# A change to a kernel

A Trainium2 kernel in raw Bass. Each change is traced through the code before it is run; then its result is given, and at the end why.

## The inputs

From the reference program:

~~~python
kernel_name = 'mk_adaln_attn_ffn_d2_seqx_r4_74af43'
~~~

The reference program's inputs, by name, type and shape:

~~~text
x: float32 [4, 512, 512]
fside_BxSxS_0: float32 [4, 512, 512]
cond_512: float32 [4, 128]
L0_cond_w: float32 [512]
L0_cond_u: float32 [512]
L0_attn_in_proj_w: float32 [2320, 512]
L0_attn_conv_w: float32 [1280, 4]
L0_attn_conv_b: float32 [1280]
L0_attn_dt_bias: float32 [16]
L0_attn_A_log: float32 [16]
L0_attn_D_skip: float32 [16]
L0_attn_norm_w: float32 [1024]
L0_attn_out_proj_w: float32 [512, 1024]
L0_cond2_w: float32 [512]
L0_cond2_u: float32 [512]
L0_ffn_gate_w: float32 [8, 512]
L0_ffn_gate_b: float32 [8]
L0_ffn_w1: float32 [8, 1024, 512]
L0_ffn_b1: float32 [8, 1024]
L0_ffn_w2: float32 [8, 512, 512]
L0_ffn_b2: float32 [8, 512]
L1_cond_w: float32 [512]
L1_cond_u: float32 [512]
L1_attn_w_q: float32 [512, 2048]
L1_attn_w_kv: float32 [512, 1024]
L1_attn_w_dense: float32 [2048, 512]
L1_cond2_w: float32 [512]
L1_cond2_u: float32 [512]
L1_ffn_gate_w: float32 [1408, 512]
L1_ffn_up_w: float32 [1408, 512]
L1_ffn_down_w: float32 [512, 1408]
L1_ffn_gate_s: float32 [1408]
L1_ffn_up_s: float32 [1408]
L1_ffn_down_s: float32 [512]
~~~

## The kernel

This version passes the check below. Parts that the changes do not touch are left out, as marked.

~~~python
from contextlib import ExitStack
import numpy as np
import concourse.bass as bass
from concourse import mybir
F32, F32R, BF16, I32 = mybir.dt.float32, mybir.dt.float32r, mybir.dt.bfloat16, mybir.dt.int32
ALU, ACT, AX = mybir.AluOpType, mybir.ActivationFunctionType, mybir.AxisListType
P = 128
BATCH, T, C = 4, 512, 512
KC = C // P
TB = T // P
N_GATES = 4
TILES = BATCH * KC
EXP30 = float(np.exp(np.float32(30.0)))
# ... lines 14 to 20 left out
E, I_MOE = 8, 512
M_PIECES, M_PIECE = 3, KC * I_MOE
MOE_W = M_PIECES * M_PIECE
TOKENS = BATCH * T
NT = TOKENS // P
NBLK = (2 * TOKENS + E * (P - 1)) // P
# ... lines 27 to 55 left out
G_ATT = G_MOE + NBLK // MOE_BLOCKS + 1
# ... lines 57 to 63 left out
def network(nc, xT, fT, condT, cols_d, rows_d, w_in_d, w_out_d, moe_d, gw_d, bias_d, rc_d, att_d, ffn_d, outT):
    g_dram = nc.dram_tensor("gates", (N_GATES * TILES, P, T), F32, kind="Internal").ap()
    u_dram = nc.dram_tensor("u_tok", (TOKENS, C), F32, kind="Internal").ap()
    y_dram = nc.dram_tensor("y_slot", (NBLK * P, C), F32, kind="Internal").ap()
# ... lines 68 to 70 left out
    with ctx:
        def sem(name):
            return ctx.enter_context(nc.semaphore(name))
        def sb(name, shape, dt=F32, stack=ctx):
            return stack.enter_context(nc.sbuf_tensor(name, shape, dt))
        XT = sb("XT", [P, KC, BATCH * T])
# ... lines 77 to 83 left out
        gw = sb("gw", [P, KC, E])
# ... lines 85 to 97 left out
        bank = [ctx.enter_context(nc.psum_tensor(f"bank{i}", [P, 512], F32)) for i in range(8)]
# ... lines 99 to 138 left out
        tx_moe = xdt[:, 0:2, :].rearrange("p a (h t) -> p (a h) t", h=2)
        with ExitStack() as s:
            m_stage = sb("m_stage", [P, MOE_W], F32, s)
            mw = sb("mw", [P, 2, 2, MOE_W], F32R, s)
            ug = sb("ug", [P, 3, C], F32, s)
# ... lines 144 to 152 left out
            sel_e = sb("sel_e", [P, 3, P], F32R, s)
            row_e = sb("row_e", [P, 1], F32, s)
            exp_of = sb("exp_of", [P, NBLK + 1], F32, s)
            idx = sb("idx", [P, NBLK], I32, s)
            idx_now = sb("idx_now", [P, 3], I32, s)
            tab = sb("tab", [P, 3, NBLK + 1], I32, s)
# ... lines 159 to 165 stand in the diff
            mx8 = sb("mx8", [P, NT, 8], F32, s)
            r4 = sb("r4", [P, 2, NT], F32, s)
            nb = sb("nb", [P, 3, E], F32, s)
            posf = sb("posf", [P, 3, 2, NT], F32, s)
            etab = sb("etab", [P, 3, NBLK + 1], F32, s)
            ecmp = sb("ecmp", [P, NBLK + 1, E], F32, s)
            idx_f = sb("idx_f", [P, NBLK], F32, s)
            with ExitStack() as s2:
                ut = sb("ut", [P, 4, C], F32, s2)
            with ExitStack() as s2:
                oh_r = sb("oh_r", [P, 2 * NT, P], BF16, s2)
                oh_j = sb("oh_j", [P, 2 * NT, NBLK], F32, s2)
                oh_v = sb("oh_v", [P, 2 * NT, 2, NBLK], BF16, s2)
# ... lines 179 to 225 left out
        gm_fetched, x_tanh, u_ready = sem("gm_fetched"), sem("x_tanh"), sem("u_ready")
        g_fetched = [sem(f"g_fetched{b}") for b in range(BATCH)]
        u_hi_ready, u_split = sem("u_hi_ready"), sem("u_split")
        dve_step = sem("dve_step")
        dt_raw, dt_abs, dt_exp, dA_ready = sem("dt_raw"), sem("dt_abs"), sem("dt_exp"), sem("dA_ready")
        proj_done, tap0, conv_tapped, conv_tanh, act_ready = (
            sem("proj_done"), sem("tap0"), sem("conv_tapped"), sem("conv_tanh"), sem("act_ready"))
        cs_done, cs_neg, w_exp, ct_hi, ct_ready = sem("cs_done"), sem("cs_neg"), sem("w_exp"), sem("ct_hi"), sem("ct_ready")
        x_transposed, xdt_done, bc_done, bc_copied = sem("x_transposed"), sem("xdt_done"), sem("bc_done"), sem("bc_copied")
        s_done, state_done = sem("s_done"), sem("state_done")
        z_done, z_tanh, zs_done = sem("z_done"), sem("z_tanh"), sem("zs_done")
        r_done, l_done, m_ready, yy_done, y_done = sem("r_done"), sem("l_done"), sem("m_ready"), sem("yy_done"), sem("y_done")
# ... lines 238 to 249 stand in the diff
        y_stored = [sem(f"y_stored{i}") for i in range(2)]
        tu_done, bu_hi_ready, bu_split, g_done, l2_done, m_tanh, m_act, y_ready, ty_done, by_hi_ready, y_split, dn_done, out_copied = (
            sem("tu_done"), sem("bu_hi_ready"), sem("bu_split"), sem("g_done"), sem("l2_done"), sem("m_tanh"), sem("m_act"),
            sem("y_ready"), sem("ty_done"), sem("by_hi_ready"), sem("y_split"), sem("dn_done"), sem("out_copied"))
        og_in = [sem(f"og_in{i}") for i in range(2)]
        cb_first, cb_sum, cb_T, cb_done = sem("cb_first"), sem("cb_sum"), sem("cb_T"), sem("cb_done")
# ... lines 256 to 266 left out
        fw_hi_ready, fw_split = sem("fw_hi_ready"), sem("fw_split")
        f_up, f_tanh, f_lin, f_used, f_yready, f_hi_ready, f_split, f_down, fx_acc = (
            sem("f_up"), sem("f_tanh"), sem("f_lin"), sem("f_used"), sem("f_yready"), sem("f_hi_ready"), sem("f_split"),
            sem("f_down"), sem("fx_acc"))
        stored = sem("stored")
        FIRST, FIRST_DMA = 1, 16
# ... lines 273 to 279 stand in the diff
        FG, FU, FD = bank[0:2], bank[2:4], bank[4:8]
        S_AT = [(2, 256, 256), (2, 0, 256), (1, 0, 384), (0, 0, 512)]
        PR_AT = [0, 128, 384, 768]
        def tok(b):
            return bass.ds(b * T, T)
# ... lines 285 to 303 left out
        def finish(sp, s, count, per):
            n = 0
            for b in range(BATCH):
                sp.wait_ge(s, count - per * (BATCH - 1 - b))
                sp.dma_start(o_view[:, :, b * T:(b + 1) * T], XT[:, :, b * T:(b + 1) * T]).then_inc(stored, 16)
# ... lines 309 to 346 left out
        def att_lo(eng, ops, n, part):
            eng.wait_ge(aw_hi_ready[part], n)
            o = slice(*PART[part])
            ops.tensor_tensor(aw_lo[:, o], aw_in[:, o], aw_hi[:, o].bitcast(F32), ALU.subtract).then_inc(aw_split[part], 1)
# ... lines 351 to 397 left out
        def gate_inverse(eng, k, s, half=None):
# ... lines 399 to 402 left out
            else:
                o = slice(half * (T // 2), (half + 1) * (T // 2))
# ... lines 405 to 422 left out
        def gate_result(eng, k, s):
# ... lines 424 to 426 left out
            mult(d1, r, d1, ALU.mult)
            mult(d0, r, d0, ALU.mult)
            eng.drain()
            mult(v0, v0, d1, ALU.mult).then_inc(g_pool, 1)
            mult(v1, v1, d0, ALU.mult).then_inc(g_pool, 1)
# ... lines 432 to 451 stand in the diff
            return trip + G_MOE, LATE
        def pre_buf(i):
            return xdt[:, i // 2, (i % 2) * T:(i % 2 + 1) * T]
        pre_v, pre_ek = ([pre_buf(i + o) for i in range(KC)] for o in (0, KC))
        pre_eu = [state[:, i // 2, (i % 2) * T:(i % 2 + 1) * T] for i in range(KC)]
        block = ctx.enter_context(nc.Block())
        @block.sync
        def _(sp):
# ... lines 460 to 464 left out
            sp.dma_start(gw[:], gw_d).then_inc(loaded, 16)
# ... lines 466 to 469 left out
            for b in range(BATCH):
                sp.dma_start(XT[:, :, b * T:(b + 1) * T], x_view[:, :, b * T:(b + 1) * T]).then_inc(x_loaded, 16)
            def gates(b, last):
# ... lines 473 to 483 left out
                else:
                    for nxt in range(BATCH):
                        fetch_gate(1, nxt, uf1[:, nxt], g_fetched[nxt])
                    g_store(sp, G_MOE - 1, 0)
            def fetch_gate(layer, b, dst, fetched):
                first = TILES * layer + b * KC
                pairs = (first + KC - G_VEC) // 2
                if layer < 2:
# ... lines 492 to 501 left out
            sp.wait_ge(x_added, KC * BATCH)
# ... lines 503 to 505 left out
                sp.dma_start(bias_f[32 * h:32 * h + E, :], bias_d).then_inc(loaded, 16)
            def stage(e):
                for p in range(M_PIECES):
                    if not isinstance(e, int):
                        sp.wait_ge(w_split, M_PIECES * (e - 1) + p + 1)
# ... lines 511 to 519 stand in the diff
                stage(e)
            sp.wait_ge(dn_done, FIRST + NBLK)
            for i in range(2):
                sp.wait_ge(y_stored[i], FIRST_DMA + 16 * ((NBLK + 1 - i) // 2))
            def att_load(g, part):
                src = att_d[g] if isinstance(g, int) else att_d[bass.ds(g, 1)].rearrange("o p w -> (o p) w")
                o = slice(*PART[part])
                sp.dma_start(aw_in[:, o], src[:, o]).then_inc(a_staged[part], 16)
            for b in range(BATCH):
                fetch_gate(2, b, u_g[:, :, b * T:(b + 1) * T], g_fetched[b])
# ... lines 530 to 547 left out
            for b in range(BATCH):
# ... lines 549 to 551 left out
                fetch_gate(3, b, u_g[:, :, b * T:(b + 1) * T], g_fetched[b])
# ... lines 553 to 561 left out
        def _(pool):
# ... lines 563 to 586 left out
                    gate_add(pool, k, s, t)
                gate_den_product(pool, k, s)
                gate_result(pool, k, s)
            with pool.Fori(0, G_MOE // 2) as two:
                for s in range(2):
                    pair_gate(two * 2 + s, s)
# ... lines 593 to 602 stand in the diff
                nc.gpsimd.tensor_copy(idx_now[:, q:q + 1], idx[:, bass.ds(j, 1)])
                pool.drain()
                nc.gpsimd.indirect_dma_start(ug[:, q, :], None, u_dram, bass.IndirectOffsetOnAxis(
                    ap=idx_now[:, q:q + 1], axis=0)).then_inc(gathered[q], 16)
            pool.wait_ge(route_vec, IDX_READY)
            for i in range(4):
# ... lines 609 to 611 left out
            with pool.Fori(0, NBLK // MOE_BLOCKS) as trip:
# ... lines 613 to 635 left out
            def first_outputs():
                pool.wait_ge(dn_done, FIRST + NBLK)
                for i in range(2):
                    pool.wait_ge(y_stored[i], FIRST_DMA + 16 * ((NBLK + 1 - i) // 2))
                for a in range(TB):
                    gather_out(a)
            tail = moe_pair(NBLK // MOE_BLOCKS)
# ... lines 643 to 665 left out
        def _(act):
# ... lines 667 to 675 left out
            A(dec0[:], dec0[:], ACT.Exp, scale=-1.0).then_inc(setup_act, 1)
            A(a_neg[:], rows[:, HEADS_M:2 * HEADS_M], ACT.Exp).then_inc(setup_act, 1)
            act.wait_ge(setup_mm, 1)
            A(tf[:], bank[0][:, 0:BATCH], ACT.Tanh, scale=0.5).then_inc(setup_act, 1)
# ... lines 680 to 690 left out
            def tanh_x(k, b, dst, reused):
                if reused is not None:
                    act.wait_ge(u_ready, FIRST + reused)
                A(dst, XT[:, :, tok(b)], ACT.Tanh, scale=0.5).then_inc(x_tanh, 1)
            act.wait_ge(pre_in, 16 * KC + 16)
            for j in range(XC):
                A(w_out[:, j, :], w_out[:, j, :], ACT.Copy, scale=col("norm_w", j)).then_inc(setup_act, 1)
            act.wait_ge(x_loaded, 16 * BATCH)
            tanh_x(0, 0, txm, None)
            with act.Fori(0, BATCH) as b:
                act.wait_ge(dt_abs, b + 1)
                A(d_e[:], d_a[:], ACT.Exp, scale=-1.0).then_inc(dt_exp, 1)
                def first_tap(q, ch):
# ... lines 704 to 706 left out
                    A(acc[q % 2], PJ[q % 2][:], ACT.Identity, bias=col("conv_b", ch),
                      scale=col("conv_w", 4 * ch + 3)).then_inc(tap0, 1)
                def conv_sig(q):
# ... lines 710 to 712 left out
                    A(cth[q % 2], acc[q % 2], ACT.Tanh).then_inc(conv_tanh, 1)
                for q, ch in enumerate(CONV_ORDER):
# ... lines 715 to 723 left out
                    if q == 5:
# ... lines 725 to 727 left out
                        A(csT[0:HEADS_M, :], EB[0:HEADS_M, :], ACT.Copy).then_inc(ct_hi, 1)
                conv_sig(N_CONV - 1)
                for tb in range(TB):
                    act.wait_ge(bc_done, TB * b + tb + 1)
                    A(b_tok[:, tb, :], SM[:, 192:320], ACT.Copy).then_inc(bc_copied, 1)
                    A(cb[:, tb, :], SM[:, 320:448], ACT.Copy).then_inc(bc_copied, 1)
# ... lines 734 to 741 left out
                for j in range(PAIRS):
# ... lines 743 to 753 left out
                    A(tz[:, j % 2, :], PJ[j % 2][:], ACT.Tanh, scale=0.5).then_inc(z_tanh, 1)
# ... lines 755 to 763 left out
                square(PAIRS - 1)
                act.wait_ge(ssq_done, PAIRS * (b + 1))
                A(e2[:], SM[:], ACT.Sqrt, scale=1.0 / D_IN, bias=eps_c[:]).then_inc(rms_done, 1)
                with act.If(b < BATCH - 1):
                    tanh_x(b + 1, (b + 1) % BATCH, txm, b + 1)
                with act.If(b == BATCH - 1):
# ... lines 770 to 777 stand in the diff
            A(ex[:], lg[:], ACT.Exp).then_inc(lg_exp, 1)
            def up_tanh(j, q):
                act.wait_ge(g_done, j + 1)
                if not (isinstance(j, int) and j == 0):
                    act.wait_ge(y_ready, j)
                A(m_t[:], UG[q][:], ACT.Tanh, scale=0.851).then_inc(m_tanh, 1)
            def u_hi_copy(j):
                act.wait_ge(tu_done, j + 1)
                A(bu_hi[:].rearrange("p k t -> p (k t)"), TP[:], ACT.Copy).then_inc(bu_hi_ready, 1)
            def split_hi(e, slot):
                for p in range(M_PIECES):
                    act.wait_ge(m_staged[p], 16 * (e + 1))
                    o = slice(p * M_PIECE, (p + 1) * M_PIECE)
                    act.wait_ge(masks_ready, N_MASKS)
                    dst = mw[:, slot, 0, o] if isinstance(slot, int) else mw[:, bass.ds(slot, 1), 0, o].rearrange("p o w -> p (o w)")
                    A(dst, m_stage[:, o], ACT.Copy).then_inc(mw_hi_ready, 1)
            def block_act(pair, h, q, flags, last):
# ... lines 795 to 798 left out
                A(by_hi[:].rearrange("p k t -> p (k t)"), TP[:], ACT.Copy).then_inc(by_hi_ready, 1)
# ... lines 800 to 813 left out
                A(m_o[:, o, :], DN[:], ACT.Copy, scale=0.5).then_inc(out_copied, 1)
# ... lines 815 to 822 left out
            act.wait_ge(route_vec, IDX_READY)
            act.wait_ge(route_vec, TAB_READY)
# ... lines 825 to 829 left out
            with act.Fori(0, NBLK // 6) as pair:
                for h in range(2):
                    flags = [act.value_load(tab[0:1, 2, bass.ds(pair * 6 + (3 * h + q), 1)], min_val=0, max_val=1) for q in range(3)]
                    for q in range(3):
                        block_act(pair, h, q, flags, False)
            flags = [act.value_load(tab[0:1, 2, NBLK - 3 + q:NBLK - 2 + q], min_val=0, max_val=1) for q in range(2)]
# ... lines 836 to 842 stand in the diff
                    act.wait_ge(cb_done, TB * (b + 1))
                A(u_in[:, :, tok(b % BATCH)], XT[:, :, tok(b % BATCH)], ACT.Tanh, scale=0.5).then_inc(x_tanh, 1)
                act.wait_ge(u_ready, FIRST + k + 1)
                act.wait_ge(masks_ready, N_MASKS)
                A(u_hi[:, :, tok(b % BATCH)], u_in[:, :, tok(b % BATCH)], ACT.Copy).then_inc(u_hi_ready, 1)
            def att_hi(n, part):
                act.wait_ge(a_staged[part], 16 * n)
                o = slice(*PART[part])
                A(aw_hi[:, o], aw_in[:, o], ACT.Copy).then_inc(aw_hi_ready[part], 1)
            def k_hi_copy(i):
# ... lines 853 to 855 left out
                A(k_hi[:], PP[KV_BANK][:], ACT.Copy).then_inc(k_hi_ready, 1)
            def vt_copy(i):
                act.wait_ge(v_done, i + 1)
                A(vT[:], PP[KV_BANK][:], ACT.Copy).then_inc(vt_copied, 1)
            def v_hi_copy(i):
                act.wait_ge(vt_done, i + 1)
                A(v_hi[:], TT_[0][:].rearrange("p (a d) -> p a d", a=TB), ACT.Copy).then_inc(v_hi_ready, 1)
            def q_hi_copy(i, h):
                act.wait_ge(q_done, HPG * i + h + 1)
                A(q_hi[:, h % 2, :], PP[Q_BANK[h]][:], ACT.Copy).then_inc(q_hi_ready, 1)
            def probs_exp(i, h):
# ... lines 867 to 869 left out
                for qb in range(TB):
                    bk, c0, _ = S_AT[qb]
                    w = (qb + 1) * P
                    A(probs[:, h % 2, PR_AT[qb]:PR_AT[qb] + w], S_[bk][:, c0:c0 + w], ACT.Exp,
                      bias=nmx[:, h % 2, qb:qb + 1], scale=SCALE,
                      accum_out=rsum[:, h % 2, qb:qb + 1]).then_inc(exp_done, 1)
            def pt_hi_copy(i, h):
                for r, (bk, w, c0) in enumerate(T_GROUP):
                    act.wait_ge(t_done, 3 * (HPG * i + h) + r + 1)
                    A(pt_hi[:, c0:c0 + w], TT_[bk][:, 0:w], ACT.Copy).then_inc(pt_hi_ready, 1)
            def ctx_hi(i, h):
                act.wait_ge(c_done, FIRST + HPG * i + h + 1)
                A(cx_hi[:, h, :], PP[C_BANK[h]][:], ACT.Copy).then_inc(c_hi_ready, 1)
# ... lines 883 to 950 left out
            def ffn_hi(s, par, uses, free):
# ... lines 952 to 954 left out
                A(fw_hi[:, par, :], f_stage[:, par, :], ACT.Copy).then_inc(fw_hi_ready, 1)
            def ffn_y(s, b):
# ... lines 957 to 961 left out
                A(f_t[:], FG[b % 2][:], ACT.Tanh, scale=f_sc[:, 0:1]).then_inc(f_tanh, 1)
                A(f_u[:], FU[b % 2][:], ACT.Copy, scale=f_sc[:, 1:2]).then_inc(f_lin, 1)
                act.wait_ge(f_yready, FIRST + k + 1)
                A(f_hi[:, b % 2, :], f_y[:], ACT.Copy).then_inc(f_hi_ready, 1)
# ... lines 966 to 982 left out
        def _(dve):
            dve.sem_inc(ob_read, KC)
            for counted in (u_ready, fw_split, f_split, pt_split, ax_acc, f_yready, fx_acc):
# ... lines 986 to 1048 left out
            def gated(k, u, tx, fetched, n):
                dve.wait_ge(x_tanh, k + 1)
                dve.wait_ge(fetched, 16 * n)
                V.scalar_tensor_tensor(u, tx, 1.0, u, ALU.add, ALU.mult).then_inc(u_ready, 1)
# ... lines 1053 to 1055 left out
            def moe_input(b):
                gated(BATCH + b, uf1[:, b].rearrange("p k t -> p (k t)"), tx_moe.rearrange("p k t -> p (k t)"), g_fetched[b], 1)
            mamba_input(0)
            inverse((0, 0))
            with dve.Fori(0, BATCH) as b:
# ... lines 1061 to 1104 left out
                for q, ch in enumerate(CONV_ORDER):
# ... lines 1106 to 1113 left out
                    if q == 6:
# ... lines 1115 to 1117 left out
                        V.tensor_tensor(csT[32:32 + HEADS_M, :], EB[0:HEADS_M, :], csT[0:HEADS_M, :].bitcast(F32),
                                        ALU.subtract).then_inc(ct_ready, 1)
# ... lines 1120 to 1133 left out
                def state_sum(tb):
                    dve.wait_ge(s_done, (TB - 1) * b + tb + 1)
                    for half in range(2):
                        o = slice(half * 512, half * 512 + 512)
# ... lines 1138 to 1151 left out
                for tb in range(TB):
# ... lines 1153 to 1155 left out
                    for dst, factor in ((xdt2[:, :], dts), (xdt[:, tb, :], dt_t)):
                        if factor is dts and tb == TB - 1:
                            continue
                        for half in range(2):
                            o = slice(half * 512, half * 512 + 512)
# ... lines 1161 to 1219 left out
                dve.wait_ge(rms_done, b + 1)
# ... lines 1221 to 1223 left out
                with dve.If(b == BATCH - 1):
                    for nxt in range(BATCH - 1):
                        moe_input(nxt)
                dens(fourth)
                step.wait()
                for m in range(KC):
# ... lines 1230 to 1234 left out
                    V.tensor_tensor(XT[:, m, tok(b)], XT[:, m, tok(b)], tz[:, m % 2, :], ALU.add).then_inc(x_added, 1)
                assert step.n == DVE_MAMBA, step.n
            def flat(t_):
                return t_.rearrange("p k t -> p (k t)")
            route = Steps(dve, dve_step)
            route.base = DVE_MAMBA * BATCH
            def rconst(name, n, at=0):
                return rc[:, RC[name] + at:RC[name] + at + n]
# ... lines 1243 to 1249 stand in the diff
                    dve.wait_ge(loaded, 64 + 48)
                    each(V.tensor_scalar(bias_f[:, 2 * I_MOE:], bias_f[:, 2 * I_MOE:], 2.0, None, ALU.mult))
                    each(V.tensor_copy(bias_r[:], bias_f[:]))
                    route.inc(V.tensor_tensor(bias_r[32:32 + E, :], bias_f[32:32 + E, :], bias_r[32:32 + E, :].bitcast(F32), ALU.subtract))
            wide = [P, NT, E]
            dve.wait_ge(route_mm, LGP_DONE)
            gb = rows[:, 2 * HEADS_M:2 * HEADS_M + E].unsqueeze(1).to_broadcast(wide)
            each(V.tensor_tensor(lg[:], LGP[:, 0:NT * E].rearrange("p (a e) -> p a e", a=NT), gb, ALU.add))
# ... lines 1258 to 1262 left out
            each(V.tensor_tensor(eq[:], lg[:], m2, ALU.is_equal))
            V.tensor_tensor(lg[:], lg[:], mx8[:, :, 0:1].to_broadcast(wide), ALU.subtract).then_inc(route_vec, 1)
            rst = rconst("rst", NT * E)
            route.inc(V.tensor_reduce(r4[:, 0, :], gt[:], AX.X, ALU.add))
            each(V.tensor_tensor_scan(pre[:].rearrange("p a e -> p (a e)"), rst, eq[:].rearrange("p a e -> p (a e)"), 0.0,
                                      ALU.mult, ALU.add))
            each(V.tensor_scalar(r4[:, 0, :], r4[:, 0, :], -1.0, 2.0, ALU.mult, ALU.add))
            each(V.tensor_tensor(pre[:], pre[:], r4[:, 0, :].unsqueeze(2).to_broadcast(wide), ALU.is_le))
            each(V.tensor_tensor(eq[:], eq[:], pre[:], ALU.mult))
            V.tensor_tensor(gt[:], gt[:], eq[:], ALU.add).then_inc(route_vec, 1)
            dve.wait_ge(route_vec, MASK_READY)
# ... lines 1274 to 1276 left out
            each(V.tensor_tensor(wx[:], ex[:], gt[:], ALU.mult))
            route.inc(V.scalar_tensor_tensor(sel1[:], pre[:], 1.5, gt[:], ALU.is_lt, ALU.mult))
            each(V.tensor_reduce(r4[:, 0, :], wx[:], AX.X, ALU.add))
            route.inc(V.tensor_tensor(sel2[:], gt[:], sel1[:], ALU.subtract))
            each(V.reciprocal(r4[:, 1, :], r4[:, 0, :]))
            dve.wait_ge(route_mm, PREFIX_DONE)
            each(V.tensor_copy(excl[:].rearrange("p a e -> p (a e)").rearrange("p (e a) -> p e a", e=E),
                               LGP[:, 256:384].rearrange("p (a e) -> p e a", a=NT)))
            each(V.tensor_tensor_scan(incl[:].rearrange("p a e -> p (a e)"), rconst("rst2", NT * E),
# ... lines 1286 to 1288 left out
            route.inc(V.tensor_tensor(excl[:], incl[:], excl[:], ALU.subtract))
            cmp_ = rtmp[:].rearrange("p a e -> p (a e)").rearrange("p (e a) -> p e a", e=E)
            each(V.tensor_tensor(cmp_, by_e[:, :, NT - 1:NT].to_broadcast([P, E, NT]),
                                 rconst("full", NT).unsqueeze(1).to_broadcast([P, E, NT]), ALU.is_gt))
            each(V.tensor_reduce(nb[:, 0, :], cmp_, AX.X, ALU.add))
            each(V.tensor_tensor_scan(nb[:, 1, :], ones[:, 0:E], nb[:, 0, :], 0.0, ALU.mult, ALU.add))
            each(V.tensor_tensor(nb[:, 2, :], nb[:, 1, :], nb[:, 0, :], ALU.subtract))
            route.inc(V.tensor_tensor(posm[:], LGP[:, 128:256].rearrange("p (a e) -> p a e", a=NT),
                                      ex_e.rearrange("p e a -> p a e"), ALU.add))
            each(V.tensor_scalar(nb[:, 2, :], nb[:, 2, :], float(P), None, ALU.mult))
            each(V.tensor_tensor(posm[:], posm[:], nb[:, 2, :].unsqueeze(1).to_broadcast(wide), ALU.add))
            for k, sel in enumerate((sel1, sel2)):
                each(V.tensor_tensor(rtmp[:], sel[:], posm[:], ALU.mult))
                each(V.tensor_reduce(posf[:, 0, k, :], rtmp[:], AX.X, ALU.add))
            each(V.tensor_scalar(posf[:, 1], posf[:, 0], 63.5, 1.0 / P, ALU.subtract, ALU.mult))
            each(V.tensor_scalar(posf[:, 1], posf[:, 1], ROUND, ROUND, ALU.add, ALU.subtract))
            each(V.scalar_tensor_tensor(posf[:, 2], posf[:, 1], -float(P), posf[:, 0], ALU.mult, ALU.add))
            def choices(i, n):
                return posf[:, i].rearrange("p k a -> p (k a)").unsqueeze(2).to_broadcast([P, 2 * NT, n])
            dve.wait_ge(route_mm, U_DONE)
# ... lines 1309 to 1312 left out
            each(V.tensor_tensor(oh_j[:], choices(1, NBLK), rconst("iota", NBLK).unsqueeze(1).to_broadcast([P, 2 * NT, NBLK]),
                                 ALU.is_equal))
            route.inc(V.tensor_tensor(oh_v[:, :, 0, :], oh_j[:], rconst("blk", 2 * NT).unsqueeze(2).to_broadcast([P, 2 * NT, NBLK]),
                                      ALU.mult))
            V.tensor_scalar(oh_v[:, :, 1, :], oh_j[:], rconst("place", 1), None, ALU.mult).then_inc(route_vec, 1)
            each(V.tensor_tensor(ecmp[:], nb[:, 1, :].unsqueeze(1).to_broadcast([P, NBLK + 1, E]),
                                 rconst("iota", NBLK + 1).unsqueeze(2).to_broadcast([P, NBLK + 1, E]), ALU.is_le))
            each(V.tensor_reduce(etab[:, 0, :], ecmp[:], AX.X, ALU.add))
# ... lines 1321 to 1326 stand in the diff
            route.inc(V.tensor_copy(row_e[:], rconst("row", 1)))
            V.tensor_copy(tab[:], etab[:]).then_inc(route_vec, 1)
            route.inc(V.tensor_copy(pos_i[:], posf[:, 0]))
            each(V.tensor_tensor(wx[:], wx[:], r4[:, 1, :].unsqueeze(2).to_broadcast(wide), ALU.mult))
# ... lines 1331 to 1344 stand in the diff
                              for i in range(2))
                    V.tensor_tensor(lo, m_stage[:, o], hi.bitcast(F32), ALU.subtract).then_inc(w_split, 1)
            def select(j, q):
                if not (isinstance(j, int) and j < 3):
                    dve.wait_ge(dn_done, FIRST + j - 2)
# ... lines 1350 to 1358 left out
            def u_lo_split(j):
                dve.wait_ge(bu_hi_ready, j + 1)
                V.tensor_tensor(flat(bu_lo[:]), TP[:], flat(bu_hi[:]).bitcast(F32), ALU.subtract).then_inc(bu_split, 1)
            def block_dve(pair, h, q, flags, last):
                j = pair * 6 + (3 * h + q)
                dve.wait_ge(by_hi_ready, j + 1)
                V.tensor_tensor(flat(by_lo[:]), TP[:], flat(by_hi[:]).bitcast(F32), ALU.subtract).then_inc(y_split, 1)
# ... lines 1366 to 1368 left out
                if not (last and q == 2):
                    with dve.If(flags[q] != 0):
                        e = dve.value_load(tab[0:1, 1, j + 1:j + 2] if last else tab[0:1, 1, bass.ds(j + 1, 1)], min_val=1, max_val=E - 1)
                        split_lo(e, e % 2)
# ... lines 1373 to 1378 left out
                    scans((k, s), 0)
                elif (h, q) == (0, 1):
                    scans((k, s), 1)
                elif (h, q) == (0, 2):
                    inverse((k, s))
# ... lines 1384 to 1392 stand in the diff
            clamp(moe_pair(0), 0)
            clamp(moe_pair(0), 1)
            with dve.Fori(0, NBLK // 6) as pair:
                for h in range(2):
                    flags = [dve.value_load(tab[0:1, 2, bass.ds(pair * 6 + (3 * h + q), 1)], min_val=0, max_val=1) for q in range(3)]
                    for q in range(3):
                        block_dve(pair, h, q, flags, False)
            flags = [dve.value_load(tab[0:1, 2, NBLK - 3 + q:NBLK - 2 + q], min_val=0, max_val=1) for q in range(2)]
            for q in range(3):
                block_dve(NBLK // 6, 0, q, flags, True)
# ... lines 1403 to 1409 left out
                                       ALU.add).then_inc(cb_sum, 1)
            def combine(b, tb):
                a = b * TB + tb
                dve.wait_ge(cb_T, a + 1)
                xa_ = XT[:, :, bass.ds(a % NT * P, P)]
# ... lines 1415 to 1426 stand in the diff
                V.tensor_tensor(k_lo[:], PP[KV_BANK][:], k_hi[:].bitcast(F32), ALU.subtract).then_inc(k_split, 1)
            def v_lo_split(i):
                dve.wait_ge(v_hi_ready, i + 1)
                V.tensor_tensor(v_lo[:], TT_[0][:].rearrange("p (a d) -> p a d", a=TB), v_hi[:].bitcast(F32),
                                ALU.subtract).then_inc(v_split, 1)
            def q_lo_split(i, h):
                dve.wait_ge(q_hi_ready, HPG * i + h + 1)
                V.tensor_tensor(q_lo[:, h % 2, :], PP[Q_BANK[h]][:], q_hi[:, h % 2, :].bitcast(F32),
                                ALU.subtract).then_inc(q_split, 1)
# ... lines 1436 to 1451 left out
            def pt_lo_split(i, h, groups):
                for r in groups:
                    bk, w, c0 = T_GROUP[r]
                    dve.wait_ge(pt_hi_ready, 3 * (HPG * i + h) + r + 1)
                    V.tensor_tensor(pt_lo[:, c0:c0 + w], TT_[bk][:, 0:w], pt_hi[:, c0:c0 + w].bitcast(F32),
                                    ALU.subtract).then_inc(pt_split, 1)
            def ctx_lo(i, h):
                dve.wait_ge(c_hi_ready, HPG * i + h + 1)
                V.tensor_tensor(cx_lo[:, h, :], PP[C_BANK[h]][:], cx_hi[:, h, :].bitcast(F32),
                                ALU.subtract).then_inc(c_split, 1)
            def dense_add(i, m):
                dve.wait_ge(dense_done, KC * i + m + 1)
                xm = XT[:, m, tok(i % BATCH)]
# ... lines 1465 to 1570 left out
            def ffn_lo(s, par):
                dve.wait_ge(fw_hi_ready, s + 1)
                V.tensor_tensor(fw_lo[:, par, :], f_stage[:, par, :], fw_hi[:, par, :].bitcast(F32),
                                ALU.subtract).then_inc(fw_split, 1)
            def ffn_y(s, b):
# ... lines 1576 to 1582 left out
                V.tensor_tensor(f_lo[:, b % 2, :], f_y[:], f_hi[:, b % 2, :].bitcast(F32), ALU.subtract).then_inc(f_split, 1)
            def ffn_add(s, b):
                for m in range(KC):
                    dve.wait_ge(f_down, FIRST + KC * (s * BATCH + b) + m + 1)
                    xm = XT[:, m, b * T:(b + 1) * T]
# ... lines 1588 to 1614 left out
        def _(pe):
            for counted in (z_done, dn_done, c_done, f_down):
                pe.sem_inc(counted, FIRST)
            M = nc.tensor.matmul
            pe.wait_ge(masks_ready, N_MASKS)
            pe.wait_ge(loaded, 64)
            M(bank[0][:, 0:BATCH], ones[:], condT_s[:], start=True, stop=True).then_inc(setup_mm, 1)
            pe.wait_ge(w_loaded, 16)
            with pe.Fori(0, BATCH) as b:
                pe.wait_ge(u_ready, FIRST + b + 1)
                for tb in range(TB):
                    for k in range(KC):
                        mm = M(SM[:, tb * HEADS_M:(tb + 1) * HEADS_M], um[:, k, tb * P:(tb + 1) * P], w_in[:, k, DT_COL:IN_COLS],
                               start=(k == 0), stop=(k == KC - 1))
                mm.then_inc(dt_raw, 1)
                def project(dst, c0):
                    for k in range(KC):
                        mm = M(dst[:], w_in[:, k, c0:c0 + P], um[:, k, :], start=(k == 0), stop=(k == KC - 1))
                    return mm
                for q, ch in enumerate(CONV_ORDER):
# ... lines 1635 to 1639 left out
                    if q == 3:
                        pe.wait_ge(dA_ready, b + 1)
                        M(SM[:, 64:64 + NB], tri[:], d_A[:], start=True, stop=True)
                        M(SM[:, 128:128 + NB], ones[:], d_A[:], start=True, stop=True)
                        for tb in range(TB):
                            mm = M(EB[0:HEADS_M, tb * P:(tb + 1) * P], d_A[:, tb * HEADS_M:(tb + 1) * HEADS_M], tri[:],
                                   start=True, stop=True)
                        mm.then_inc(cs_done, 1)
                def sums(j):
                    if j:
                        pe.wait_ge(l_done, 9 * (PAIRS * b + j))
                    for hh in range(2):
                        M((R0, R1)[hh][:], ident_b[:], neg4[:].rearrange("p a l -> p (a l)"), start=True, stop=False)
                        M((R0, R1)[hh][:], sel_h[:, 2 * j + hh:2 * j + hh + 1].to_broadcast([P, P]), csT[:], start=False, stop=True)
                    M(EB[:], sel_p[:, j, :], csT[:], start=True, stop=True).then_inc(r_done, 1)
                def block_state(tb):
# ... lines 1656 to 1659 left out
                    for half in range(2):
                        mm = M(PJ[half][:], b_tok[:, tb, :], xdt2[:, half * 512:(half + 1) * 512], start=True, stop=True)
                    mm.then_inc(s_done, 1)
                for tb in range(TB):
                    o = slice(tb * P, (tb + 1) * P)
# ... lines 1665 to 1674 left out
                    M(SM[:, 320:448], bT[:, o], cT[:, o], start=True, stop=True).then_inc(bc_done, 1)
# ... lines 1676 to 1692 left out
                for j in range(PAIRS):
# ... lines 1694 to 1696 left out
                    for hh in range(2):
                        for tb in range(TB):
                            M(YD[hh * HD:(hh + 1) * HD, tb * P:(tb + 1) * P], xdt[:, tb, (2 * j + hh) * HD:(2 * j + hh + 1) * HD],
                              lm[:, j % 2, hh, tb * P:(tb + 1) * P], start=True, stop=True)
                    for tb in range(1, TB):
                        mm = M(YO[:, tb * P:(tb + 1) * P], state[:, tb - 1, j * P:(j + 1) * P], cT[:, tb * P:(tb + 1) * P],
# ... lines 1703 to 1707 left out
                    if j:
                        pe.wait_ge(sq_done, PAIRS * b + j)
                        M(SM[:], ones[:], sq[:, (j - 1) % 2, :], start=(j == 1), stop=False).then_inc(ssq_done, 1)
# ... lines 1711 to 1713 left out
                for m in range(KC):
                    for j in range(XC):
                        if m == 0:
                            pe.wait_ge(y_done, PAIRS * b + j + 1)
                        if m == 1 and j == XC // 2:
                            pe.wait_ge(sq_done, PAIRS * (b + 1))
                            M(SM[:], ones[:], sq[:, 1, :], start=False, stop=True).then_inc(ssq_done, 1)
                        mm = M(OB[m][:], w_out[:, j, m * P:(m + 1) * P], xa[:, j, :], start=(j == 0), stop=(j == XC - 1))
# ... lines 1722 to 1748 stand in the diff
            M(LGP[:, 128:256], rc[:, RC["before"]:RC["before"] + P], gt2, start=True, stop=True).then_inc(route_mm, 1)
            M(LGP[:, 256:384], ones[:], gt2, start=True, stop=True).then_inc(route_mm, 1)
            pe.wait_ge(route_vec, ONEHOT_READY)
            for c in range(2 * NT):
                mm = M(LGP[:, 0:2 * NBLK], oh_r[:, c, :], oh_v[:, c].rearrange("p v j -> p (v j)"), start=(c == 0), stop=(c == 2 * NT - 1))
            mm.then_inc(route_mm, 1)
            def product(out, x_hi, x_lo, slot, c0, q, bias):
                M(out, sel_e[:, q, :], bias_r[:, bias:bias + C], start=True, stop=False)
                for kc in range(KC):
                    o = slice(c0 + kc * C, c0 + (kc + 1) * C)
                    hi, lo = ((mw[:, slot, i, o] if isinstance(slot, int) else mw[:, bass.ds(slot, 1), i, o].rearrange("p o w -> p (o w)"))
                              for i in range(2))
                    M(out, x_hi[:, kc, :], hi, start=False, stop=False)
                    M(out, x_hi[:, kc, :], lo, start=False, stop=False)
                    mm = M(out, x_lo[:, kc, :], hi, start=False, stop=(kc == KC - 1))
                return mm
            def up_glu(j, q, e, slot):
                pe.wait_ge(bu_split, j + 1)
                pe.wait_ge(sel_ready, j + 1)
                pe.wait_ge(w_split, M_PIECES * e + 1)
                product(UG[q][:], bu_hi, bu_lo, slot, 0, q, 0).then_inc(g_done, 1)
            def up_lin(j, q, e, slot):
                pe.wait_ge(w_split, M_PIECES * e + 2)
                product(UL[q][:], bu_hi, bu_lo, slot, M_PIECE, q, I_MOE).then_inc(l2_done, 1)
            def inputs_T(j, q, it):
                pe.wait_ge(gathered[q], 16 * (it + 1))
                for kc in range(KC):
                    mm = transposed(TP[:, kc * P:(kc + 1) * P], ug[:, q, kc * P:(kc + 1) * P])
                mm.then_inc(tu_done, 1)
            def block_pe(it, q, last):
# ... lines 1779 to 1782 left out
                for kc in range(KC):
                    mm = transposed(TP[:, kc * P:(kc + 1) * P], m_y[:, kc * P:(kc + 1) * P])
# ... lines 1785 to 1792 left out
                pe.wait_ge(w_split, M_PIECES * (e0 + 1))
                pe.wait_ge(out_copied, FIRST + j)
                product(DN[:], by_hi, by_lo, e0 % 2, 2 * M_PIECE, q, 2 * I_MOE).then_inc(dn_done, 1)
            pe.wait_ge(route_vec, TAB_READY)
# ... lines 1797 to 1801 left out
            with pe.Fori(0, NBLK // 3 - 1) as it:
                for q in range(3):
                    block_pe(it, q, False)
            for q in range(3):
                block_pe(NBLK // 3 - 1, q, True)
            def combine_T(b, tb):
# ... lines 1808 to 1811 left out
                for kc in range(KC):
                    mm = transposed(CB[:, kc * P:(kc + 1) * P], out_slot(b, tb)[:, s_, 0, kc * P:(kc + 1) * P])
                mm.then_inc(cb_T, 1)
            def project(dst, at, b):
                for kc in range(KC):
                    o = slice(at + kc * P, at + (kc + 1) * P)
                    mm = three(dst[:], aw_hi[:, o], aw_lo[:, o], u_hi[:, kc, tok(b)], u_lo[:, kc, tok(b)], kc == 0, kc == KC - 1)
# ... lines 1819 to 1835 left out
            def scores(i, h):
# ... lines 1837 to 1840 left out
                for qb in range(TB - 1, -1, -1):
                    bk, c0, w = S_AT[qb]
                    qs = slice(qb * P, (qb + 1) * P)
                    three(S_[bk][:, c0:c0 + w], q_hi[:, h % 2, qs], q_lo[:, h % 2, qs], k_hi[:, 0:w], k_lo[:, 0:w], qb > 0, False)
                M(S_[0][:, 3 * P:4 * P], ident_b[:], causal_b[:], start=False, stop=True)
                M(S_[1][:, 2 * P:3 * P], ident_b[:], causal_b[:], start=False, stop=True)
                mm = M(S_[2][:, P:3 * P].rearrange("p (a l) -> p a l", a=2), ident_b[:],
# ... lines 1848 to 1868 left out
            def dense(i, m):
                for h in range(HPG):
                    o = slice(A_D + h * C + m * P, A_D + h * C + (m + 1) * P)
# ... lines 1872 to 1964 left out
            def ffn_up(s, par, b):
# ... lines 1966 to 1972 left out
                x = slice(b * T, (b + 1) * T)
                for dst, gu in ((FG[b % 2], 0), (FU[b % 2], 1)):
                    for kc in range(KC):
                        o = slice(kc * 256 + gu * P, kc * 256 + (gu + 1) * P)
                        mm = three(dst[:], fw_hi[:, par, o], fw_lo[:, par, o], u_hi[:, kc, x], u_lo[:, kc, x], kc == 0, kc == KC - 1)
                mm.then_inc(f_up, 1)
            def ffn_down(s, par, b):
# ... lines 1980 to 1984 left out
                for m in range(KC):
                    o = slice(FFN_UP + m * P, FFN_UP + (m + 1) * P)
# ... lines 1987 to 1999 left out
_SHAPES = dict(xT=(C, BATCH * T), fT=(TILES, P, T), condT=(P, BATCH), cols=(P, N_COLS), rows=(P, N_ROWS),
               w_in=(P, KC, IN_COLS), w_out=(P, XC, C), moe=(E, P, MOE_W), gw=(P, KC, E), bias=(E, 2 * I_MOE + C), rc=(P, N_RC),
               att=(GROUPS, P, ATT_W), ffn=(FS, P, FFN_W))
# ... lines 2003 to 2009 left out
def lay_out(i):
# ... lines 2011 to 2021 left out
    w1 = i["L0_ffn_w1"].reshape(E, I_MOE, 2, KC, P).transpose(0, 4, 2, 3, 1).reshape(E, P, 2 * M_PIECE)
    w2 = i["L0_ffn_w2"].reshape(E, C, I_MOE // P, P).transpose(0, 3, 2, 1).reshape(E, P, M_PIECE)
# ... lines 2024 to 2028 left out
    out = dict(
# ... lines 2030 to 2034 left out
        moe=np.concatenate([w1, w2], axis=2), gw=i["L0_ffn_gate_w"].T.reshape(KC, P, E).transpose(1, 0, 2),
        bias=np.concatenate([b1[..., 0], b1[..., 1], i["L0_ffn_b2"]], axis=1), rc=routing_constants(), att=np.concatenate([wkv[0], wkv[1], wq, wd], axis=2), ffn=np.concatenate([up, down], axis=2))
# ... lines 2037 to 2049 left out
~~~

## The check

Each version is built for the chip and then run in the instruction-level simulator with its race detector on. The run must end, and the outputs must be finite and agree with the reference within bounds. A version can fail by a data race, a semaphore race, a deadlock, NaN or inf, wrong values, a read of memory that it has not written, or a refusal by the build. The simulator fills memory that was never written with NaN and refuses most reads of bytes that still belong to an earlier tile.

## Change 1, to the kernel above

~~~diff
--- before.py
+++ after.py
@@ -159,7 +159,7 @@
         with ExitStack() as s:
             sb("pad_m", [P, 3, MOE_W], F32, s)
             uf1 = sb("uf1", [P, BATCH, KC, T], F32, s)
-            lgT = sb("lgT", [E, 2, T], F32, s)
+            sb("pad_l", [P, 2 * T], F32, s)
             rc = sb("rc", [P, N_RC], F32, s)
             bias_f = sb("bias_f", [P, 2 * I_MOE + C], F32, s)
             lg, ex, gt, eq, pre, wx, sel1, sel2, posm, incl, excl, rtmp = (sb(f"rt{i}", [P, NT, E], F32, s) for i in range(12))
@@ -238,12 +238,12 @@
         sq_done, ssq_done, rms_done = (
             sem("sq_done"), sem("ssq_done"), sem("rms_done"))
         out_done, x_added = sem("out_done"), sem("x_added")
-        lgt_done, lgt_copied, lgt_used, ut_T = sem("lgt_done"), sem("lgt_copied"), sem("lgt_used"), sem("ut_T")
+        last_tanh, last_u, ut_T = sem("last_tanh"), sem("last_u"), sem("ut_T")
         ut_copied = [sem(f"ut_copied{i}") for i in range(2)]
         ut_stored = [sem(f"ut_stored{i}") for i in range(4)]
         route_mm, route_vec, lg_exp = sem("route_mm"), sem("route_vec"), sem("lg_exp")
         LGP_DONE, U_DONE, PREFIX_DONE, IDX_DONE = 1, 2, 3, 4
-        LG_SUB, MASK_READY, ONEHOT_READY, TAB_READY, IDX_READY = 1, 2, 3, 4, 5
+        LG_SUB, MASK_READY, ONEHOT_READY, IDX_READY, TAB_READY = 1, 2, 3, 4, 5
         m_staged = [sem(f"m_staged{i}") for i in range(M_PIECES)]
         mw_hi_ready, w_split, sel_ready = sem("mw_hi_ready"), sem("w_split"), sem("sel_ready")
         gathered = [sem(f"gathered{i}") for i in range(3)]
@@ -273,7 +273,7 @@
         PJ, R0, R1, EB, YD, YO, SM = bank[0:2], bank[2], bank[3], bank[4], bank[5], bank[6], bank[7]
         OB = (*PJ, R0, R1)
         XB = (R0, R1), (YD, YO)
-        LGT, UT, LGP = bank[0:2], bank[2:6], bank[6]
+        UT, LGP = bank[4:7], bank[7]
         UG, UL, DN, TP = bank[0:3], bank[3:6], bank[6], bank[7]
         CB = bank[4]
         S_, TT_, PP = bank[0:3], bank[3:5], bank[5:8]
@@ -432,20 +432,15 @@
             eng.drain()
         def token_copies(eng, b):
             odd = eng is nc.vector
-            if not odd:
-                eng.wait_ge(lgt_done, b + 1)
-                if b >= 2:
-                    eng.wait_ge(lgt_used, b - 1)
-                nc.scalar.activation(lgT[:, b % 2, :], LGT[b % 2][0:E, :], ACT.Copy).then_inc(lgt_copied, 1)
             for tb in range(1 if odd else 0, TB, 2):
                 a = b * TB + tb
                 eng.wait_ge(ut_T, a + 1)
                 if b:
                     eng.wait_ge(ut_stored[tb], 16 * b)
                 if odd:
-                    nc.vector.tensor_copy(ut[:, tb, :], UT[tb][:]).then_inc(ut_copied[1], 1)
+                    nc.vector.tensor_copy(ut[:, tb, :], UT[a % 3][:]).then_inc(ut_copied[1], 1)
                 else:
-                    nc.scalar.activation(ut[:, tb, :], UT[tb][:], ACT.Copy).then_inc(ut_copied[0], 1)
+                    nc.scalar.activation(ut[:, tb, :], UT[a % 3][:], ACT.Copy).then_inc(ut_copied[0], 1)
         def mamba_pair(b, r):
             return b * G_MAMBA + (1 + r), (1 + r) % 2
         def moe_pair(trip):
@@ -511,9 +506,8 @@
                     src = moe_d[e] if isinstance(e, int) else moe_d[bass.ds(e, 1)].rearrange("o p w -> (o p) w")
                     o = slice(p * M_PIECE, (p + 1) * M_PIECE)
                     sp.dma_start(m_stage[:, o], src[:, o]).then_inc(m_staged[p], 16)
+            stage(0)
             for a in range(NT):
-                if a == KC:
-                    stage(0)
                 sp.wait_ge(ut_copied[a % 2], a // 2 + 1)
                 sp.dma_start(u_dram[a * P:(a + 1) * P, :], ut[:, a % 4, :]).then_inc(ut_stored[a % 4], 16)
             with sp.Fori(1, E) as e:
@@ -593,10 +587,6 @@
             pair_gate(G_MOE - 1, (G_MOE - 1) % 2)
             pool.wait_ge(x_added, KC * BATCH)
             done(nc.gpsimd.memset(bias_f[:], 0.0))
-            for p in range(M_PIECES):
-                pool.wait_ge(mw_hi_ready, p + 1)
-                o = slice(p * M_PIECE, (p + 1) * M_PIECE)
-                nc.gpsimd.tensor_tensor(mw[:, 0, 1, o], m_stage[:, o], mw[:, 0, 0, o].bitcast(F32), ALU.subtract).then_inc(w_split, 1)
             def gather(j, q):
                 if not (isinstance(j, int) and j < 3):
                     pool.wait_ge(tu_done, j - 2)
@@ -770,8 +760,10 @@
                     act.wait_ge(x_added, KC * (BATCH - 1))
                     for nxt in range(BATCH - 1):
                         tanh_x(BATCH + nxt, nxt, tx_moe, BATCH + nxt)
-            act.wait_ge(x_added, KC * BATCH)
-            tanh_x(2 * BATCH - 1, BATCH - 1, tx_moe, 2 * BATCH - 1)
+            act.wait_ge(u_ready, FIRST + 2 * BATCH - 1)
+            for m in range(KC):
+                act.wait_ge(x_added, KC * (BATCH - 1) + m + 1)
+                A(tx_moe[:, m, :], XT[:, m, tok(BATCH - 1)], ACT.Tanh, scale=0.5).then_inc(last_tanh, 1)
             for b in range(BATCH):
                 token_copies(act, b)
             act.wait_ge(route_vec, LG_SUB)
@@ -836,7 +828,7 @@
             for q in range(3):
                 block_act(NBLK // 6, 0, q, flags, True)
             def gated_input(b, ffn=False):
-                k = (3 if ffn else 2) * BATCH + b
+                k = (3 if ffn else 2) * BATCH + b - 1
                 if ffn:
                     act.wait_ge(ax_acc, FIRST + KC * (NI - BATCH + b + 1))
                 else:
@@ -1243,7 +1235,11 @@
             def each(ins):
                 route.inc(ins)
                 route.wait()
-            moe_input(BATCH - 1)
+            dve.wait_ge(g_fetched[BATCH - 1], 16)
+            for m in range(KC):
+                dve.wait_ge(last_tanh, m + 1)
+                u = uf1[:, BATCH - 1, m, :]
+                V.scalar_tensor_tensor(u, tx_moe[:, m, :], 1.0, u, ALU.add, ALU.mult).then_inc(last_u, 1)
             for b in range(BATCH):
                 token_copies(dve, b)
                 if b == 1:
@@ -1321,6 +1317,11 @@
             route.inc(V.memset(etab[:, 1, 0:1], 0.0))
             route.inc(V.memset(etab[:, 2, NBLK:NBLK + 1], 0.0))
             each(V.tensor_scalar(etab[:, 0, :], etab[:, 0, :], E - 1.0, None, ALU.min))
+            dve.wait_ge(route_mm, IDX_DONE)
+            each(V.tensor_copy(idx_f[:], LGP[:, NBLK:2 * NBLK]))
+            each(V.scalar_tensor_tensor(idx_f[:], LGP[:, 0:NBLK], float(P), idx_f[:], ALU.mult, ALU.add))
+            V.tensor_copy(idx[:], idx_f[:]).then_inc(route_vec, 1)
+            dve.wait_ge(route_vec, IDX_READY)
             each(V.tensor_scalar(etab[:, 1, 1:NBLK + 1], etab[:, 0, 0:NBLK], 1.0, E - 1.0, ALU.add, ALU.min))
             each(V.tensor_tensor(etab[:, 2, 0:NBLK], etab[:, 1, 1:NBLK + 1], etab[:, 1, 0:NBLK], ALU.subtract))
             route.inc(V.tensor_copy(exp_of[:], etab[:, 0, :]))
@@ -1331,14 +1332,9 @@
             for k, sel in enumerate((sel1, sel2)):
                 each(V.tensor_tensor(rtmp[:], sel[:], wx[:], ALU.mult))
                 each(V.tensor_reduce(we[:, k, :], rtmp[:], AX.X, ALU.add))
-            dve.wait_ge(route_mm, IDX_DONE)
-            each(V.tensor_copy(idx_f[:], LGP[:, NBLK:2 * NBLK]))
-            each(V.scalar_tensor_tensor(idx_f[:], LGP[:, 0:NBLK], float(P), idx_f[:], ALU.mult, ALU.add))
-            V.tensor_copy(idx[:], idx_f[:]).then_inc(route_vec, 1)
-            dve.wait_ge(route_vec, IDX_READY)
             dve.wait_ge(route_vec, TAB_READY)
-            def split_lo(e, slot):
-                for p in range(M_PIECES):
+            def split_lo(e, slot, pieces=range(M_PIECES)):
+                for p in pieces:
                     dve.wait_ge(mw_hi_ready, M_PIECES * e + p + 1)
                     o = slice(p * M_PIECE, (p + 1) * M_PIECE)
                     hi, lo = ((mw[:, slot, i, o] if isinstance(slot, int) else mw[:, bass.ds(slot, 1), i, o].rearrange("p o w -> p (o w)"))
@@ -1384,9 +1380,12 @@
                 elif (h, q) == (1, 2):
                     clamp((k + 1, s), 0)
                     clamp((k + 1, s), 1)
+            split_lo(0, 0, (0,))
             select(0, 0)
             select(1, 1)
+            split_lo(0, 0, (1,))
             u_lo_split(0)
+            split_lo(0, 0, (2,))
             glu(0, 0)
             inner(0, 0)
             u_lo_split(1)
@@ -1415,12 +1414,12 @@
                 V.tensor_tensor(xa_, xa_, CB[:].rearrange("p (k t) -> p k t", k=KC), ALU.add).then_inc(cb_done, 1)
             def gated_input(b, ffn=False):
                 layer = 3 if ffn else 2
-                k = layer * BATCH + b
+                k = layer * BATCH + b - 1
                 u = u_in[:, :, tok(b % BATCH)]
                 dve.wait_ge(x_tanh, k + 1)
                 dve.wait_ge(g_fetched[b], 16 * layer)
                 V.scalar_tensor_tensor(u, u, 1.0, u_g[:, :, tok(b % BATCH)], ALU.add, ALU.mult).then_inc(u_ready, 1)
-                dve.wait_ge(u_hi_ready, k - 2 * BATCH + 1)
+                dve.wait_ge(u_hi_ready, k - 2 * BATCH + 2)
                 V.tensor_tensor(u_lo[:, :, tok(b % BATCH)], u, u_hi[:, :, tok(b % BATCH)].bitcast(F32), ALU.subtract).then_inc(u_split, 1)
             def k_lo_split(i):
                 dve.wait_ge(k_hi_ready, i + 1)
@@ -1722,27 +1721,23 @@
                     mm.then_inc(out_done, 1)
             def transposed(out, src, dim=P):
                 return nc.tensor.transpose(out, src, ident[0:dim, 0:dim])
+            pe.wait_ge(rms_done, BATCH)
+            for b in range(BATCH):
+                if b < BATCH - 1:
+                    pe.wait_ge(u_ready, FIRST + BATCH + b + 1)
+                else:
+                    pe.wait_ge(last_u, KC)
+                for tb in range(TB):
+                    a, o = b * TB + tb, slice(tb * P, (tb + 1) * P)
+                    if a >= 3:
+                        pe.wait_ge(ut_copied[(a - 3) % 2], (a - 3) // 2 + 1)
+                    for kc in range(KC):
+                        mm = transposed(UT[a % 3][:, kc * P:(kc + 1) * P], uf1[:, b, kc, o])
+                    mm.then_inc(ut_T, 1)
+                    for kc in range(KC):
+                        mm = M(LGP[:, a * E:(a + 1) * E], uf1[:, b, kc, o], gw[:, kc, :], start=(kc == 0), stop=(kc == KC - 1))
+            mm.then_inc(route_mm, 1)
             pe.wait_ge(x_added, KC * BATCH)
-            for b in range(BATCH):
-                pe.wait_ge(u_ready, FIRST + BATCH + b + 1)
-                for kc in range(KC):
-                    mm = M(LGT[b % 2][0:E, :], gw[:, kc, :], uf1[:, b, kc, :], start=(kc == 0), stop=(kc == KC - 1))
-                mm.then_inc(lgt_done, 1)
-                for tb in range(TB):
-                    a = b * TB + tb
-                    if a >= 4:
-                        pe.wait_ge(ut_copied[a % 2], (a - 4) // 2 + 1)
-                    for kc in range(KC):
-                        mm = transposed(UT[tb][:, kc * P:(kc + 1) * P], uf1[:, b, kc, tb * P:(tb + 1) * P])
-                    mm.then_inc(ut_T, 1)
-                pe.wait_ge(lgt_copied, b + 1)
-                for tb in range(TB):
-                    a = b * TB + tb
-                    mm = transposed(LGP[:, a * E:(a + 1) * E], lgT[:, b % 2, tb * P:(tb + 1) * P], E)
-                if b == BATCH - 1:
-                    mm.then_inc(route_mm, 1)
-                else:
-                    mm.then_inc(lgt_used, 1)
             pe.wait_ge(loaded, 64 + 48)
             pe.wait_ge(route_vec, MASK_READY)
             gt2 = gt[:].rearrange("p a e -> p (a e)")
~~~

### Trace

1. The hunks in order.
- `lgT` becomes `pad_l` [P, 2*T].
- Semaphores: `lgt_*` go, `last_tanh` and `last_u` come. `IDX_READY` becomes 4 and `TAB_READY` 5.
- PSUM: `UT` moves to banks 4 to 6, `LGP` to bank 7.
- `token_copies`: the lgT copy goes and the bank index becomes `a % 3`.
- SP: `stage(0)` comes before the token stores.
- Pool: the three lo splits of slot 0 go.
- ACT: the last tanh is cut into four pieces on `last_tanh`. `gated_input` uses k one lower.
- DVE: the last MoE input is cut into four. The idx computation moves before the table and weight work. `split_lo` gains `pieces` and is called three times. `gated_input` counts shift.
- PE: logits go directly into `LGP`, starting after `rms_done`.

2. Is the new logits product legal and correct? `M(LGP[:, a*E:(a+1)*E], uf1[:, b, kc, o], gw[:, kc, :])` contracts over channels and gives [128 tokens, 8]. That is the layout DVE reads with `"p (a e) -> p a e"`. For a=0 the columns are 0:8, for a=7 56:64, for a=15 120:128. Groups are sequential, so each `start` clears bits only after the previous group ended. The Trainium skill's PSUM page says that start clears bits and not data. `gw` was loaded under `loaded`, and PE waited for 64 at its beginning. The final `mm` increments `route_mm` to 1, so LGP_DONE holds, and the next increments give 2, 3 and 4.

3. Are banks 4 to 7 free at `pe.wait_ge(rms_done, BATCH)`? SM is bank 7, and its last printed reader is the ACT Sqrt that makes this increment. YD and YO are banks 5 and 6. PE waited on `y_done` for every j of the last batch. EB is used for the pair work before that. The projection outputs `OB` are banks 0 to 3, disjoint from 4 to 7. No printed access collides.

4. Bank reuse in `UT[a % 3]`: a=3 waits `ut_copied[0]` >= 1 (token 0). a=4 waits `ut_copied[1]` >= 1 (token 1). a=9 waits `ut_copied[0]` >= 4 (token 6). a=15 waits `ut_copied[0]` >= 7 (token 12). Each is the earlier occupant of that bank. ACT takes even tokens, DVE odd ones, so the counts match.

5. Could the last MoE input block itself? `u_ready` starts at 1, gains 4 in Mamba and 3 from `moe_input`, making 8. ACT waits FIRST + 7 = 8, so `tx_moe` has been consumed. ACT then waits `x_added` 13, 14, 15, 16, which DVE supplies before it waits on `last_tanh`. `last_u` reaches 4, which PE wants as KC. PE had already issued the projections behind `x_added`. No cycle appears.

6. Later counts: `x_tanh` stands at 7, and layer 2, b=0 has k=7. DVE waits 8, which ACT's first increment gives. ACT waits `u_ready` 9, from 8 plus one. `u_hi_ready` wants 7-8+2 = 1. Layer 3, b=3: k=14, and the waits are x_tanh 15, u_ready 16 and u_hi_ready 8, all exact. Any waits on these in the omitted SP lines cannot be judged.

7. Weight split: `split_lo(0, 0, (0,))`, then (1,), then (2,), raise `w_split` to 1, 2, 3. PE's `up_glu` wants 1, `up_lin` 2 and the down product 3. Piece 1 precedes `u_lo_split(0)`, and piece 2 precedes `glu(0, 0)`. `mw_hi_ready` comes from ACT, whose call for expert 0 is left out. The removed pool waits preceded the gathers, so ACT's hi copies could not have depended on a gather. SP's stage(1) piece p still waits for `w_split` p+1.

8. Route values: DVE increments in order lg (1), gt (2), oh_v (3), idx (4), tab (5). The names match. PE writes TP, bank 7, only after TAB_READY=5, by which time the idx reads of LGP are over. So what did IDX_READY being last protect before? Pool waits `pool.wait_ge(route_vec, IDX_READY)`, now 4, and `gather` then writes `ug[:, q, :]` by indirect DMA. DVE at that moment has still to do the etab, `pos_i`, wx, rtmp and `we` work.

9. Where does `ug` lie against that scratch? Its ExitStack holds `m_stage`, `mw`, `ug`. MOE_W is 6144, so m_stage is 24576 bytes and mw 98304. Relative to the stack's base, ug occupies 122880 to 129024: q=0 to 124928, q=1 to 126976, q=2 to the end. The stack closes, and the scratch stack starts again at the same base with `pad_m` (73728), which spans exactly m_stage and mw slot 0. `uf1` follows to 106496, and `pad_l` ends at 110592. Then come `rc`, `bias_f` (1536*4 = 6144), and twelve 512-byte tensors.

10. `N_RC` is left out. The printed names need rst 128, rst2 128, before 128, iota 40, blk 32, full 16, place and row: about 474 words, 1896 bytes. Then bias_f ends near 118632 and rt0 starts there. rtmp (rt11) lies at about 124264 to 124776, inside ug q=0. mx8 follows to 125288, then r4 to 125416, nb to 125512, posf to 125896 and etab to 126376, all inside q=1. Does the unknown size matter? With a larger rc, wx at 119296 + 4*N_RC would have to pass 129024, needing N_RC above about 2430, to clear ug. Moderate changes leave a live tensor (rtmp) under ug.

11. Is there an ordering? After increment 4, DVE runs `each(V.tensor_scalar(etab[:, 1, 1:NBLK + 1], ...))`, `V.tensor_copy(tab[:], etab[:])`, `V.tensor_copy(pos_i[:], posf[:, 0])`, the multiplication by `r4[:, 1, :]`, and the rtmp pairs feeding `we`. Pool's copy into `idx_now`, drain and the gathers for q=0, 1, 2 wait on nothing printed from those. For j < 3 even the `tu_done` wait is skipped. Lines 609 to 611 are left out; stores of `u_dram` are the natural subject there, and those finish earlier. DVE waits for none of the `gathered` semaphores in this stretch. In the old order idx came after the last `we` reduction, so value 5 covered all scratch reads. Value 4 does not.

12. Forecast. The earlier idx publication lets the gather DMA overwrite etab, posf, r4 and rtmp while DVE still reads and writes them. This is unordered sharing of SBUF bytes, on every run, and a detector should report it before corrupted tables or weights reach an output. Wrong values are the consequence ranked second. The remaining doubt is a hidden wait in the omitted pool lines or an unusually large `rc`.

Verdict before the run: it fails with a data race (chance of passing: 13 in 100).

### Result

The version failed with a data race.

~~~text
RaceCondition: Single-core race (core 0)
WRITE(rt11) without proper synchronization with prior op WRITE(ug) that updates gathered0 to 16, but this WRITE only waited on gathered0 >= 0. The prior op is SDMA packets on SWDGE queue 0 (qPoolDynamic) engines 0,1,2,3,4,5,6,7,8,9,10,11,12,13,14,15 (#0 on engine 0).
Prior Instruction I-629 :  PL DMACopy out=[dt.float32@ug_set:[[1536, 128], [1, 512]]] in=[dt.float32@u_tok_set:[[512, 2048], [1, 512]], dt.int32@idx_now_set:[[3, 128], [1, 1]], R[Pool_last_index_627]] queue=qPoolDynamic mode=Copy oob_is_err=True cce_op=AluOpType.bypass single_packet=False ant_dge_precooked=False  update:S[gathered0]+=16
Current Instruction I-4639 : DVE TensorTensor wait:S[dve_step]>=386 out=[dt.float32@rt11_set:[[128, 128], [1, 128]]] in=[dt.float32@rt6_set:[[128, 128], [1, 128]], dt.float32@rt5_set:[[128, 128], [1, 128]]] op=AluOpType.mult  update:S[dve_step]++1
~~~

## Trying a fix

Steps 9 to 11 found it: I-629 is the gather into `ug` (`gathered0` += 16), I-4639 the `rtmp` product (`rt11`, `dve_step` >= 386). Publication of `idx` is to follow the last `we` reduction; the `LGP` reads stay early.

~~~diff
--- before.py
+++ after.py
@@ -244,5 +244,5 @@
         route_mm, route_vec, lg_exp = sem("route_mm"), sem("route_vec"), sem("lg_exp")
         LGP_DONE, U_DONE, PREFIX_DONE, IDX_DONE = 1, 2, 3, 4
-        LG_SUB, MASK_READY, ONEHOT_READY, IDX_READY, TAB_READY = 1, 2, 3, 4, 5
+        LG_SUB, MASK_READY, ONEHOT_READY, TAB_READY, IDX_READY = 1, 2, 3, 4, 5
         m_staged = [sem(f"m_staged{i}") for i in range(M_PIECES)]
         mw_hi_ready, w_split, sel_ready = sem("mw_hi_ready"), sem("w_split"), sem("sel_ready")
@@ -1321,6 +1321,4 @@
             each(V.tensor_copy(idx_f[:], LGP[:, NBLK:2 * NBLK]))
             each(V.scalar_tensor_tensor(idx_f[:], LGP[:, 0:NBLK], float(P), idx_f[:], ALU.mult, ALU.add))
-            V.tensor_copy(idx[:], idx_f[:]).then_inc(route_vec, 1)
-            dve.wait_ge(route_vec, IDX_READY)
             each(V.tensor_scalar(etab[:, 1, 1:NBLK + 1], etab[:, 0, 0:NBLK], 1.0, E - 1.0, ALU.add, ALU.min))
             each(V.tensor_tensor(etab[:, 2, 0:NBLK], etab[:, 1, 1:NBLK + 1], etab[:, 1, 0:NBLK], ALU.subtract))
@@ -1333,4 +1331,6 @@
                 each(V.tensor_tensor(rtmp[:], sel[:], wx[:], ALU.mult))
                 each(V.tensor_reduce(we[:, k, :], rtmp[:], AX.X, ALU.add))
+            V.tensor_copy(idx[:], idx_f[:]).then_inc(route_vec, 1)
+            dve.wait_ge(route_vec, IDX_READY)
             dve.wait_ge(route_vec, TAB_READY)
             def split_lo(e, slot, pieces=range(M_PIECES)):
~~~

Value 5 now follows every scratch access, each completed through `dve_step`, so the gathers cannot meet `rt11` or its neighbours. Value 4 still follows both reads of `LGP`, so PE may write `TP` in bank 7. The number of `dve_step` increments is unchanged. The remaining risk is a second fault further on, in the early `stage(0)`, the three weight splits or shifted counts in lines left out; the order of publication itself is that of the passing version. Chance of passing: 82 in 100.

The patched version passed the check.

The run confirms that no race is left in the simulator; the patched version was not run on a chip. The patch cures the fault: `IDX_READY`, again 5, follows the last `we` reduction. It keeps the early `LGP` reads and `idx_f` arithmetic, and gives up the early release of the gathers. One statement of the try is false: not every scratch access completes through `dve_step`. The copy into `tab` reads `etab` and completes through its own increment of `route_vec`, which Pool's wait for 5 also counts. No run tested the restored order of `TAB_READY` and `IDX_READY` alone. No other printed place shows a need for mending.

## Why change 1 failed

An increment covers only the accesses ordered before it. Where two allocation stacks share bytes, the later user's write must be ordered after the earlier user's last access. Here the scratch stack lies over the closed stack of `ug`, and the gathers had only the increment of `IDX_READY`. The rule comes from the code's allocation and waits; the Trainium skill's DMA page adds that only the full completion count shows landed data. Before the change, `idx` was published after the last `we` reduction. A chip could be harmed too: nothing printed in the failing version stops the DMA and DVE from spoiling gathered tokens or `rtmp`.

The trace in hindsight. Steps 8, 9 and 11 decided it, and they hold: the earlier increment, the byte map and the absent wait. One detail of step 10 is false: at its N_RC of 474, `mx8` begins at about 124,800, so its first bytes lie in q=0 and not in q=1; the forecast does not rest on it.

Step 10 rests on an estimate of the unprinted N_RC. The message supports the overlap with the q=0 part, which needs N_RC below 640. Step 11 left Pool lines 609 to 611 open; the message shows that they supply no order between this gather and DVE's write. The overlap with posf, r4 and `etab` named in step 12 is not in the message and stays likely. Step 7 leaned on ACT's unprinted call for expert 0; the pass of the patched version removes that doubt for the simulator.

To carry over. When a change publishes a semaphore earlier, list what its waiter reads and writes and compare those byte ranges, across closed allocation stacks, with every buffer the producer still touches after the increment. An overlap in which either side writes needs another order.
